# A change to a kernel

A Trainium2 kernel in Tile. Each change is traced through the code before it is run; then its result is given, and at the end why.

## The inputs

From the reference program:

~~~python
kernel_name = 'mk_seq_preln_d1_jaxref_r4_f75eec'
_drawn_inputs = setup_inputs
def setup_inputs(seed: int=0):
    np.random.seed(seed)
    _w = jnp.asarray
    def _L0_attn_setup():
        import jax, jax.numpy as jnp
        import numpy as np
        D_IN = 256
        D_OUT = 256
        key = jax.random.key(seed)
        kx, kq, kk, kv = jax.random.split(key, 4)
        x = jax.random.normal(kx, (4, 512, D_IN), dtype=jnp.float32)
        s = 1.0 / np.sqrt(D_IN)
        Wq = jax.random.uniform(kq, (D_IN, D_OUT), jnp.float32, -s, s)
        Wk = jax.random.uniform(kk, (D_IN, D_OUT), jnp.float32, -s, s)
        Wv = jax.random.uniform(kv, (D_IN, D_OUT), jnp.float32, -s, s)
        return {'x': x, 'Wq': Wq, 'Wk': Wk, 'Wv': Wv}
    _L0_attn_in = _L0_attn_setup()
    def _L0_ffn_setup():
        import jax, jax.numpy as jnp
        import numpy as np
        B, S, H = (2, 512, 256)
        E_ROUTED = 8
        TOP_K = 2
        I = 512
        key = jax.random.key(seed)
        ks = jax.random.split(key, 9)
        s = 0.02
        return {'x': jax.random.normal(ks[0], (B, S, H), dtype=jnp.float32), 'shared_gate': jax.random.normal(ks[1], (I, H), dtype=jnp.float32) * s, 'shared_up': jax.random.normal(ks[2], (I, H), dtype=jnp.float32) * s, 'shared_down': jax.random.normal(ks[3], (H, I), dtype=jnp.float32) * s, 'gate_w': jax.random.normal(ks[4], (E_ROUTED, H, I), dtype=jnp.float32) * s, 'up_w': jax.random.normal(ks[5], (E_ROUTED, H, I), dtype=jnp.float32) * s, 'down_w': jax.random.normal(ks[6], (E_ROUTED, I, H), dtype=jnp.float32) * s, 'router_w': jax.random.normal(ks[7], (E_ROUTED, H), dtype=jnp.float32) * s, 'routing_bias': jnp.zeros((E_ROUTED,), dtype=jnp.float32)}
    _L0_ffn_in = _L0_ffn_setup()
    _d = {'L0_attn_x': _L0_attn_in['x'], 'L0_attn_Wq': _L0_attn_in['Wq'], 'L0_attn_Wk': _L0_attn_in['Wk'], 'L0_attn_Wv': _L0_attn_in['Wv'], 'L0_ffn_shared_gate': _L0_ffn_in['shared_gate'], 'L0_ffn_shared_up': _L0_ffn_in['shared_up'], 'L0_ffn_shared_down': _L0_ffn_in['shared_down'], 'L0_ffn_gate_w': _L0_ffn_in['gate_w'], 'L0_ffn_up_w': _L0_ffn_in['up_w'], 'L0_ffn_down_w': _L0_ffn_in['down_w'], 'L0_ffn_router_w': _L0_ffn_in['router_w'], 'L0_ffn_routing_bias': _L0_ffn_in['routing_bias']}
    _x0 = _d['L0_attn_x']
    _d['L0_attn_x'] = jax.random.normal(jax.random.fold_in(jax.random.key(seed), 1), (8, 512, 256), dtype=_x0.dtype)
    del _x0
    return _d
def setup_inputs(seed=0):
    import zlib
    import numpy as np
    out = dict(_drawn_inputs(seed))
    spreads = {'L0_ffn_routing_bias': (0.0, 0.8)}
    factors = {'L0_ffn_gate_w': 3.398,
     'L0_ffn_up_w': 3.355,
     'L0_ffn_down_w': 3.355,
     'L0_ffn_router_w': 3.923,
     'L0_ffn_shared_gate': 2.858,
     'L0_ffn_shared_up': 2.692,
     'L0_ffn_shared_down': 2.703}
    for name, (base, spread) in spreads.items():
        noise = np.random.default_rng([zlib.crc32(name.encode()), seed]).standard_normal(out[name].shape)
        drawn = base * np.exp(spread * noise) if base else spread * noise
        out[name] = jnp.asarray(drawn.astype(out[name].dtype))
    for name, factor in factors.items():
        out[name] = (out[name] * factor).astype(out[name].dtype)
    return out
~~~

## The kernel

This version passes the check below. Parts that the changes do not touch are left out, as marked.

~~~python
from contextlib import ExitStack
from functools import partial
import concourse.bass as bass
import concourse.tile as tile
from concourse import mybir
from concourse.bass import ds, ts
from concourse.masks import make_causal_mask, make_identity, make_upper_triangular
from concourse._compat import with_exitstack
F32 = mybir.dt.float32
I32 = mybir.dt.int32
AF = mybir.ActivationFunctionType
ALU = mybir.AluOpType
AX = mybir.AxisListType
PSUM = bass.MemoryType.PSUM
DRAM = bass.MemoryType.DRAM
P = 128
EPS = 1e-5
MASKED = -1e30
SYNC = mybir.DependencyInfo(mybir.DependencyClass.Sync, mybir.DependencyReason.DATA)
IN_TABLE = "the table's entries are worked out below from counts of tokens, and lie within these bounds for any counts"
@with_exitstack
def kernel_body(
# ... lines 23 to 37 left out
):
    nc = tc.nc
    B, S, D = x.shape
    E, _, I = gate_w.shape
    TOP = 2
    NT = S // P
    ND = D // P
    NI = I // P
    NALL = B * NT
    T = B * S
    NS = (TOP * T + E * (P - 1)) // P
    OWN = T + P
    SPARE = NS - TOP * T // P
    MEAN = TOP * T // P + E // 2
    SURE = MEAN - 2
    ROWS = E * OWN + SPARE * P
    WE = 2 * ND * I + NI * D
    W = D + 2
    assert B == E, "each sequence's attention has one expert's weights loaded beside it"
    EARLY = B // 2
    LATE = range(EARLY, B - 1)
    RS = 1.0 / D ** 0.5
    assert D == 256, "the scale of the scores is a power of two, so it goes into a weight exactly"
    const = ctx.enter_context(tc.tile_pool(name="const", bufs=1))
    keep = ctx.enter_context(tc.tile_pool(name="keep", bufs=1))
    small = ctx.enter_context(tc.tile_pool(name="small", bufs=4))
    dram = ctx.enter_context(tc.tile_pool(name="dram", bufs=1, space=DRAM))
    ps_t = ctx.enter_context(tc.tile_pool(name="ps_t", bufs=2, space=PSUM))
    ps_m = ctx.enter_context(tc.tile_pool(name="ps_m", bufs=4, space=PSUM))
    ps_o = ctx.enter_context(tc.tile_pool(name="ps_o", bufs=2, space=PSUM))
    rows_h = dram.tile([ROWS, W], F32, tag="rows_h", name="rows_h")
    rows_y = dram.tile([TOP * T + P, D], F32, tag="rows_y", name="rows_y")
    x2_d = [dram.tile([P, NT, D], F32, tag=f"x2d{b}", name=f"x2d{b}") for b in range(B)]
    sh_d = {b: dram.tile([P, NT, D], F32, tag=f"shd{b}", name=f"shd{b}") for b in range(B) if b not in LATE}
    hT_d = {b: dram.tile([P, ND, S], F32, tag=f"hTd{b}", name=f"hTd{b}") for b in LATE}
    wv_sb = const.tile([P, ND, D], F32, tag="wv", name="wv_sb")
    w_qk = const.tile([P, ND, D], F32, tag="w_qk", name="w_qk")
    r_sb = const.tile([P, ND, E], F32, tag="router", name="r_sb")
    bias_sb = const.tile([P, E], F32, tag="bias", name="bias_sb")
    ident = const.tile([P, P], F32, tag="ident", name="ident")
    make_identity(nc, ident)
    causal = const.tile([P, P], F32, tag="causal", name="causal")
    make_causal_mask(nc, causal, MASKED)
    minus_half = const.tile([P, NT], F32, tag="mhalf", name="minus_half")
    nc.gpsimd.memset(minus_half, -0.5)
    before = const.tile([P, P], F32, tag="before", name="before")
    make_upper_triangular(nc, before, 1.0, diag=False)
    ones = const.tile([P, P], F32, tag="ones", name="ones")
    nc.gpsimd.memset(ones, 1.0)
    order = const.tile([P, NT, E], F32, tag="order", name="order")
    base = const.tile([P, NT, E], F32, tag="base", name="base")
# ... lines 89 to 91 left out
    steps = const.tile([P, NALL], F32, tag="steps", name="steps")
    nc.gpsimd.iota(steps, pattern=[[P, NALL]], base=0, channel_multiplier=0,
                   allow_small_or_imprecise_dtypes=True)
    slot_no = const.tile([P, NS], F32, tag="slot_no", name="slot_no")
    nc.gpsimd.iota(slot_no, pattern=[[1, NS]], base=0, channel_multiplier=0,
                   allow_small_or_imprecise_dtypes=True)
    places = const.tile([P, NALL], F32, tag="places", name="places")
    nc.gpsimd.iota(places, pattern=[[TOP * P, NALL]], base=0, channel_multiplier=TOP,
                   allow_small_or_imprecise_dtypes=True)
    zeros = const.tile([P, W], F32, tag="zeros", name="zeros")
    nc.gpsimd.memset(zeros, 0.0)
    nc.gpsimd.memset(zeros[:, D : D + 1], -1.0)
    nc.gpsimd.iota(zeros[:, D + 1 : W], pattern=[[0, 1]], base=TOP * T, channel_multiplier=1,
                   allow_small_or_imprecise_dtypes=True)
    ready = []
    w_all = keep.tile([P, E * WE], F32, tag="w_all", name="w_all")
    w_sh = keep.tile([P, WE], F32, tag="w_sh", name="w_sh")
    def load_expert(dst, g, u, d):
        gu = ND * I
        nc.sync.dma_start(out=dst[:, :gu].rearrange("p (c i) -> p c i", c=ND), in_=g.rearrange("(c p) i -> p c i", p=P))
        nc.sync.dma_start(out=dst[:, gu : 2 * gu].rearrange("p (c i) -> p c i", c=ND), in_=u.rearrange("(c p) i -> p c i", p=P))
        return nc.sync.dma_start(out=dst[:, 2 * gu :].rearrange("p (c h) -> p c h", c=NI), in_=d.rearrange("(c p) h -> p c h", p=P))
    run = keep.tile([P, NT + 1, E], F32, tag="run", name="run")
    nc.gpsimd.memset(run, 0.0)
    hots = [keep.tile([P, NALL, E], F32, tag=f"hot{r}", name=f"hot{r}") for r in range(TOP)]
    tops = [keep.tile([P, NALL], F32, tag=f"top{r}", name=f"top{r}") for r in range(TOP)]
    def stats_of(mv, src, c):
        st = small.tile([P, 6], F32, tag="bnst", name="bnst")
        nc.vector.bn_stats(out=st, in_=src)
        nc.vector.bn_aggr(out=mv[:, c, :], in_=st)
    def rstd_of(rstd, mv):
        n = rstd.shape[1]
        var = small.tile([P, n], F32, tag=f"var{n}", name="var")
        nc.vector.tensor_scalar_add(var, mv[..., 1], EPS)
        return nc.gpsimd.tensor_tensor(out=rstd, in0=var, in1=minus_half[:, :n], op=ALU.pow).ins
    def lands(dma):
        dma = dma.ins
        tc.declare_no_dep(dma, group="dispatched", reason="every token and every blank has rows of its own")
        tc.add_to_no_dep_group("dispatched", dma)
        ready.append(dma)
    def plan_tiles(plan):
        pc = ps_o.tile([P, E], F32, tag="o", name="pc")
        nc.tensor.matmul(pc, lhsT=ones, rhs=run[:, NT, :], start=True, stop=True)
        count = plan.tile([P, E], F32, tag="count", name="count")
        nc.vector.tensor_copy(count, pc)
        blank = plan.tile([P, E], I32, tag="blank", name="blank")
        nc.vector.tensor_tensor(out=blank, in0=count, in1=base[:, 0, :], op=ALU.add)
        for e in range(E):
            row = nc.sync.value_load(blank[0:1, e : e + 1])
            row = nc.s_assert_within(row, e * OWN, e * OWN + T, skip_runtime_bounds_check_because=IN_TABLE)
            lands(nc.sync.dma_start(out=rows_h[ds(row, P), :], in_=zeros))
        more = plan.tile([P, E, NALL], F32, tag="more", name="more")
        nc.vector.tensor_tensor(
            out=more, in0=count.unsqueeze(2).to_broadcast([P, E, NALL]),
            in1=steps.unsqueeze(1).to_broadcast([P, E, NALL]), op=ALU.is_gt,
        )
        tiles = plan.tile([P, E], F32, tag="tiles", name="tiles")
        nc.vector.tensor_reduce(out=tiles, in_=more, axis=AX.X, op=ALU.add)
        ends = plan.tile([P, E], F32, tag="ends", name="ends")
        nc.vector.tensor_tensor_scan(ends, ones[:, :E], tiles, 0.0, ALU.mult, ALU.add)
        by_tile = [P, NS, E]
        past = plan.tile(by_tile, F32, tag="past", name="past")
        nc.vector.tensor_tensor(
            out=past, in0=ends.unsqueeze(1).to_broadcast(by_tile),
            in1=slot_no.unsqueeze(2).to_broadcast(by_tile), op=ALU.is_le,
        )
        whose = plan.tile([P, NS], F32, tag="whose", name="whose")
        nc.vector.tensor_reduce(out=whose, in_=past, axis=AX.X, op=ALU.add)
        nc.vector.tensor_tensor(out=past, in0=past, in1=tiles.unsqueeze(1).to_broadcast(by_tile), op=ALU.mult)
        first = plan.tile([P, NS], F32, tag="first", name="first")
        nc.vector.tensor_reduce(out=first, in_=past, axis=AX.X, op=ALU.add)
        nc.vector.tensor_tensor(out=first, in0=slot_no, in1=first, op=ALU.subtract)
        nc.vector.tensor_scalar(out=first, in0=first, scalar1=float(P), scalar2=None, op0=ALU.mult)
        table = plan.tile([P, 2, NS], I32, tag="table", name="table")
        nc.vector.scalar_tensor_tensor(
            out=table[:, 0, :], in0=whose, scalar=float(OWN), in1=first, op0=ALU.mult, op1=ALU.add
        )
        nc.vector.tensor_scalar(
            out=table[:, 1, :], in0=whose, scalar1=float(E - 1), scalar2=float(WE), op0=ALU.min, op1=ALU.mult
        )
        key = plan.tile([P, NS], F32, tag="key", name="key")
        nc.vector.tensor_scalar(
            out=key, in0=whose, scalar1=-1.0, scalar2=float(E), op0=ALU.mult, op1=ALU.add
        )
        used = plan.tile([P, 1], I32, tag="used", name="used")
        nc.vector.tensor_copy(used, ends[:, E - 1 : E])
        both = plan.tile([P, NALL], F32, tag="both", name="both")
        nc.vector.tensor_tensor(out=both, in0=tops[0], in1=tops[1], op=ALU.add)
        nc.vector.reciprocal(both, both)
        for r in range(TOP):
            nc.vector.tensor_tensor(out=tops[r], in0=tops[r], in1=both, op=ALU.mult)
        return table, key, used
    with ExitStack() as first, ExitStack() as inner:
        beside = first.enter_context(tc.tile_pool(name="beside", bufs=2, side="right"))
        work = inner.enter_context(tc.tile_pool(name="work", bufs=2))
        def fold_qk():
            turned, loaded = [], []
            for n, w in (("q", wq), ("k", wk)):
                t = beside.tile([P, ND, D], F32, tag="hT", name=f"w{n}", bufs=3)
# ... lines 191 to 195 left out
            for n, t in zip("qk", loaded):
                tT = work.tile([P, ND, D], F32, tag="qT", name=f"w{n}T")
                pt = ps_t.tile([P, ND, D], F32, tag="t", name="pt")
# ... lines 199 to 204 left out
            for c in range(ND):
                pm = ps_m.tile([P, D], F32, tag="m", name="pm")
# ... lines 207 to 212 left out
        def load_x(b):
            t = work.tile([P, NT, D], F32, tag="x", name=f"x{b}", bufs=3)
            last = nc.sync.dma_start(out=t, in_=x[b].rearrange("(c p) d -> p c d", p=P))
            return t, last.ins
        def normalize(row, xb, c, mv, rstd):
            nc.vector.tensor_scalar(
                out=row, in0=xb[:, c, :],
                scalar1=mv[:, c, 0:1], scalar2=rstd[:, c : c + 1],
                op0=ALU.subtract, op1=ALU.mult,
            )
        def turned(rows, dst):
            for k in range(ND):
                pt = ps_t.tile([P, S], F32, tag="t", name="pt")
                for c in range(NT):
                    nc.tensor.transpose(pt[:, ts(c, P)], rows[c][:, ts(k, P)], ident)
                nc.scalar.copy(dst[:, k, :], pt)
        def first_norm(xb):
            mv = small.tile([P, NT, 2], F32, tag="mv", name="mv")
            for c in range(NT):
                stats_of(mv, xb[:, c, :], c)
            rstd = small.tile([P, NT], F32, tag="rstd", name="rstd")
            rstd_of(rstd, mv)
            rows = [work.tile([P, D], F32, tag="xn", name="xn", bufs=4) for c in range(NT)]
            for c in range(NT):
                normalize(rows[c], xb, c, mv, rstd)
            xT = work.tile([P, ND, S], F32, tag="xT", name="xT")
            turned(rows, xT)
            return xT
        def project_q(xT, chunks=range(ND), qT=None):
            if qT is None:
                qT = work.tile([P, ND, S], F32, tag="qT", name="qT")
            for m in chunks:
                pm = ps_m.tile([P, S], F32, tag="m", name="pm")
                for k in range(ND):
                    nc.tensor.matmul(
                        pm, lhsT=w_qk[:, k, ts(m, P)], rhs=xT[:, k, :],
                        start=(k == 0), stop=(k == ND - 1),
                    )
                nc.scalar.copy(qT[:, m, :], pm)
            return qT
        def project_v(xT):
            v = work.tile([P, NT, D], F32, tag="v", name="v")
            for c in range(NT):
                pm = ps_m.tile([P, D], F32, tag="m", name="pm")
                for k in range(ND):
                    nc.tensor.matmul(
                        pm, lhsT=xT[:, k, ts(c, P)], rhs=wv_sb[:, k, :],
                        start=(k == 0), stop=(k == ND - 1),
                    )
                nc.vector.tensor_copy(v[:, c, :], pm)
            return v
        def scores(i, qT, xT):
            n = (i + 1) * P
            sc = ps_m.tile([P, S], F32, tag="m", name="sc")
# ... lines 267 to 272 left out
            top = small.tile([P, 1], F32, tag="top", name="top")
            nc.vector.tensor_reduce(out=top, in_=sc[:, :n], axis=AX.X, op=ALU.max, negate=True)
            ex = work.tile([P, S], F32, tag="ex", name="ex")
            tot = small.tile([P, 1], F32, tag="tot", name="tot")
            nc.scalar.activation(ex[:, :n], sc[:, :n], AF.Exp, bias=top, accum_out=tot)
            inv = small.tile([P, 1], F32, tag="inv", name="inv")
            nc.vector.reciprocal(inv, tot)
            return ex, inv
        def attend(xb, i, ex, inv, v, mv, rstd, hn, meanwhile=None):
            n = (i + 1) * P
            pt = ps_t.tile([P, S], F32, tag="t", name="pt")
            for j in range(i + 1):
                nc.tensor.transpose(pt[:, ts(j, P)], ex[:, ts(j, P)], ident)
            exT = work.tile([P, S], F32, tag="exT", name="exT")
# ... lines 287 to 289 left out
            av = ps_o.tile([P, D], F32, tag="o", name="av")
# ... lines 291 to 303 left out
        def route(b, hT, hn):
            pl = ps_o.tile([P, NT, E], F32, tag="o", name="pl")
# ... lines 306 to 312 left out
            prob = small.tile(wide, F32, tag="prob", name="prob")
# ... lines 314 to 318 left out
            for r in range(TOP):
# ... lines 320 to 325 left out
                win = small.tile([P, NT], F32, tag="win", name="win")
# ... lines 327 to 335 left out
            mask = small.tile(wide, F32, tag="mask", name="mask")
# ... lines 337 to 341 left out
            pp = ps_o.tile(wide, F32, tag="o", name="pp")
            nc.tensor.matmul(pp, lhsT=before, rhs=mask, start=True, stop=False)
            nc.tensor.matmul(pp, lhsT=ones, rhs=run[:, :NT, :], start=False, stop=True)
            place = small.tile(wide, F32, tag="place", name="place")
            nc.vector.tensor_tensor(out=place, in0=pp, in1=base, op=ALU.add)
            at = small.tile([P, TOP, NT], I32, tag="at", name="at")
            for r in range(TOP):
                pick = small.tile(wide, F32, tag="pick", name="pick")
                nc.vector.tensor_tensor(out=pick, in0=place, in1=hots[r][:, here, :], op=ALU.mult)
                slot = small.tile([P, NT], F32, tag="slot", name="slot")
                nc.vector.tensor_reduce(out=slot, in_=pick, axis=AX.X, op=ALU.add)
                nc.vector.tensor_copy(at[:, r, :], slot)
            return at
        def dispatch(at, hn, c):
            for r in range(TOP):
                lands(nc.gpsimd.indirect_dma_start(
                    out=rows_h[:, :], out_offset=bass.IndirectOffsetOnAxis(ap=at[:, r, c : c + 1], axis=0),
                    in_=hn[:, c, :], in_offset=None,
                ))
        def shared_beside(b, half, hT):
# ... lines 362 to 364 left out
            hid = beside.tile([P, NI, n], F32, tag="hid", name="hid", bufs=1)
            for m in range(NI):
                pg = ps_m.tile([P, 2, n], F32, tag="m", name="pg")
# ... lines 368 to 373 left out
                sg = beside.tile([P, n], F32, tag="sg", name="sg")
# ... lines 375 to 379 left out
            for j in range(n // P):
                po = ps_o.tile([P, D], F32, tag="o", name="po")
# ... lines 382 to 386 left out
                sh = beside.tile([P, D], F32, tag="sh", name="sh")
# ... lines 388 to 392 left out
        nxt, queued = load_x(1)
        xT = first_norm(xb)
        v = project_v(xT)
        qT = project_q(xT)
        with tc.issue_after(queued):
            queued = load_expert(w_sh, sh_gate, sh_up, sh_down).ins
        waiting = []
        sc, sent = scores(0, qT, xT), None
        for b in range(B):
            ahead_x = None
            if b + 2 < B:
                with tc.issue_after(queued):
                    ahead_x, queued = load_x(b + 2)
            ahead_T = first_norm(nxt) if b + 1 < B else None
            with tc.issue_after(queued):
                queued = load_expert(w_all[:, ts(b, WE)], gate_w[b], up_w[b], down_w[b]).ins
            if b == 0:
                for s in range(SPARE):
                    with tc.issue_after(queued):
                        ready.append(nc.sync.dma_start(out=rows_h[ds(E * OWN + s * P, P), :], in_=zeros).ins)
            mv = small.tile([P, NT, 2], F32, tag="mv2", name="mv2")
            rstd = small.tile([P, NT], F32, tag="rstd2", name="rstd2")
            hn = beside.tile([P, NT, W], F32, tag="hn", name="hn")
            for i in range(NT):
                if i + 1 < NT:
                    ahead = scores(i + 1, qT, xT)
                elif ahead_T is not None:
                    qT = project_q(ahead_T, range(1))
                    rest = partial(project_q, ahead_T, range(1, ND), qT)
# ... lines 422 to 435 left out
            hT = beside.tile([P, ND, S], F32, tag="hT", name="hT", bufs=3)
# ... lines 437 to 441 left out
            else:
                waiting += [(b, 0, hT), (b, 1, hT)]
            if b + 1 < B:
                with tc.issue_after(shared_beside(*waiting.pop(0))):
                    nc.sync.dma_start(out=x2_d[b], in_=xb)
                xb, nxt, xT = nxt, ahead_x, ahead_T
# ... lines 448 to 451 left out
        table, key, used = plan_tiles(ctx.enter_context(tc.tile_pool(name="plan", bufs=1, reuse_waits="tile")))
        while waiting:
            shared_beside(*waiting.pop(0))
    sums = ctx.enter_context(tc.tile_pool(name="sums", bufs=1, side="right", reuse_waits="tile"))
    gu = ND * I
    total = {}
    hT_late = {}
    def bring(b):
        total[b] = sums.tile([P, NT, D], F32, tag=f"total{b}", name=f"total{b}")
        nc.sync.dma_start(out=total[b], in_=x2_d[b])
        if b in LATE:
            if b - EARLY < 2:
                bring_hT(b)
        else:
            sh = sums.tile([P, NT, D], F32, tag="shl", name="shl")
            nc.sync.dma_start(out=sh, in_=sh_d[b])
            nc.vector.tensor_tensor(out=total[b], in0=total[b], in1=sh, op=ALU.add)
    def bring_hT(b):
        hT_late[b] = sums.tile([P, ND, S], F32, tag="hTl", name="hTl", bufs=2)
        nc.sync.dma_start(out=hT_late[b], in_=hT_d[b])
    with tc.tile_pool(name="routed", bufs=2, reuse_waits="tile") as routed:
        last = []
        def fetch(t):
            row = nc.sync.value_load(table[0:1, 0, t : t + 1])
            row = nc.s_assert_within(row, 0, ROWS - P, skip_runtime_bounds_check_because=IN_TABLE)
            h = routed.tile([P, W], F32, tag="h", name="h", bufs=5)
            dma = nc.sync.dma_start(out=h, in_=rows_h[ds(row, P), :])
            if t == 0:
                for other in ready:
                    tc.add_manual_dep(dma.ins, other.name, SYNC, reason="every dispatched row")
            return dma.ins, h
        def turn(h, hT=None):
            pt = ps_t.tile([P, D], F32, tag="t", name="pt")
            for k in range(ND):
                nc.tensor.transpose(pt[:, ts(k, P)], h[:, ts(k, P)], ident)
            if hT is None:
                hT = routed.tile([P, D], F32, tag="hTt", name="hTt")
            nc.scalar.copy(hT, pt)
            return hT
        def expert_up(t, hT, hid=None):
            w = nc.tensor.value_load(table[0:1, 1, t : t + 1])
            w = nc.s_assert_within(w, 0, (E - 1) * WE, skip_runtime_bounds_check_because=IN_TABLE)
            pg = ps_m.tile([P, I], F32, tag="m", name="pg")
            pu = ps_m.tile([P, I], F32, tag="m", name="pu")
            for dst, off in ((pg, 0), (pu, gu)):
                for k in range(ND):
                    nc.tensor.matmul(
                        dst, lhsT=hT[:, ts(k, P)], rhs=w_all[:, ds(w + (off + k * I), I)],
                        start=(k == 0), stop=(k == ND - 1),
                    )
            sg = routed.tile([P, I], F32, tag="sgt", name="sgt")
            nc.scalar.activation(sg, pg, AF.Silu)
            if hid is None:
                hid = routed.tile([P, I], F32, tag="hidt", name="hidt")
            nc.vector.tensor_tensor(out=hid, in0=pu, in1=sg, op=ALU.mult)
            return w, hid
        def place_of(t, h, to=None):
            if to is None:
                to = routed.tile([P, 1], I32, tag="to", name="to", bufs=4)
            nc.vector.scalar_tensor_tensor(
                out=to, in0=h[:, D : D + 1], scalar=key[:, t : t + 1], in1=h[:, D + 1 : W],
                op0=ALU.is_equal, op1=ALU.add,
            )
            return to
        def turn_hidden(hid):
            pt = ps_t.tile([P, I], F32, tag="t", name="pt")
            for m in range(NI):
                nc.tensor.transpose(pt[:, ts(m, P)], hid[:, ts(m, P)], ident)
            hidT = routed.tile([P, I], F32, tag="hidT", name="hidT")
            nc.vector.tensor_copy(hidT, pt)
            return hidT
        def expert_down(to, w, hidT):
            po = ps_o.tile([P, D], F32, tag="o", name="po")
            for m in range(NI):
                nc.tensor.matmul(
                    po, lhsT=hidT[:, ts(m, P)], rhs=w_all[:, ds(w + (2 * gu + m * D), D)],
                    start=(m == 0), stop=(m == NI - 1),
                )
            y = routed.tile([P, D], F32, tag="y", name="y", bufs=3)
            nc.scalar.copy(y, po)
            nc.gpsimd.indirect_dma_start(
                out=rows_y[:, :], out_offset=bass.IndirectOffsetOnAxis(ap=to[:, 0:1], axis=0),
                in_=y, in_offset=None,
            )
        AHEAD = 3
        opening, h = fetch(0)
        rows = [h]
        with tc.issue_after(opening):
            rows += [fetch(t)[1] for t in range(1, AHEAD)]
        hT = turn(rows[0])
        pending = None
        kept_T, kept_hid, kept_to = [
            {t: routed.tile(shape, dt, tag=f"{n}{t}", name=f"{n}{t}", bufs=1) for t in range(SURE - 1, MEAN + 1)}
            for n, shape, dt in (("kT", [P, D], F32), ("khid", [P, I], F32), ("kto", [P, 1], I32))
        ]
        for t in range(SURE):
            if t + AHEAD <= MEAN:
                with tc.issue_after(opening):
                    rows.append(fetch(t + AHEAD)[1])
            if t % 8 == 7:
                with tc.issue_after(opening):
                    bring(t // 8)
            w, hid = expert_up(t, hT, kept_hid.get(t))
            to = place_of(t, rows[t], kept_to.get(t))
            hT = turn(rows[t + 1], kept_T.get(t + 1))
            if pending is not None:
                expert_down(*pending)
            pending = (to, w, turn_hidden(hid) if t + 1 < SURE else hid)
        for t in range(SURE, MEAN + 1):
            place_of(t, rows[t], kept_to[t])
        tiles = nc.values_load(
            used[0:1, 0:1], min_val=TOP * T // P, max_val=NS, skip_runtime_bounds_check_because=IN_TABLE
        )
        def go_on(t, pending):
            with tc.If(tiles > t) as another:
                to, w, hid = pending
                hidT, hT = turn_hidden(hid), kept_T[t]
                for s in range(t, NS if t == MEAN else t + 1):
                    if MEAN <= s < NS - 1:
                        rows.append(fetch(s + 1)[1])
                    now = to, w, hidT
                    w, hid = expert_up(s, hT, kept_hid.get(s))
                    to = kept_to[s] if s <= MEAN else place_of(s, rows[s])
                    if s + 1 < NS:
                        hT = turn(rows[s + 1], kept_T.get(s + 1))
                    expert_down(*now)
                    if t == MEAN:
                        hidT = turn_hidden(hid)
                if t < MEAN:
                    go_on(t + 1, (to, w, hid))
                else:
                    expert_down(to, w, hidT)
            with another.Else():
                to, w, hid = pending
                expert_down(to, w, turn_hidden(hid))
        go_on(SURE, pending)
    final = ctx.enter_context(tc.tile_pool(name="final", bufs=2, reuse_waits="tile"))
    def hidden(b, sums_between=0):
        if b not in hT_late:
            bring_hT(b)
        hT = hT_late[b]
        hid = final.tile([P, NI, S], F32, tag="hidl", name="hidl")
        for m in range(NI):
            pg = ps_m.tile([P, S], F32, tag="m", name="pg")
            pu = ps_m.tile([P, S], F32, tag="m", name="pu")
            for dst, off in ((pg, 0), (pu, gu)):
                for k in range(ND):
                    nc.tensor.matmul(
                        dst, lhsT=w_sh[:, ds(off + k * I + m * P, P)], rhs=hT[:, k, :],
                        start=(k == 0), stop=(k == ND - 1),
                    )
            sg = final.tile([P, S], F32, tag="sgl", name="sgl")
            nc.scalar.activation(sg, pg, AF.Silu)
            product = nc.vector.tensor_tensor(out=hid[:, m, :], in0=pu, in1=sg, op=ALU.mult)
            if b == LATE[0] and m == 1:
                with tc.issue_after(product.ins):
                    add_up(NT)
            add_up(sums_between)
        return hid
# ... lines 611 to 613 left out
    line = []
# ... lines 615 to 618 left out
    YL = 7
    loaded = {}
    def load_y(i):
        if i < len(line):
            b, c = line[i]
            n = b * NT + c
            loaded[i] = final.tile([P, TOP, D], F32, tag="yl", name="yl", bufs=YL)
            nc.sync.dma_start(
                out=loaded[i], in_=rows_y[ds(n * TOP * P, TOP * P), :].rearrange("(p s) d -> p s d", s=TOP)
            )
    def store(b, c):
        nc.sync.dma_start(out=out[b, ts(c, P), :], in_=total[b][:, c, :])
    def add_y(i):
        b, c = line[i]
        n = b * NT + c
        for r in range(TOP):
            nc.vector.scalar_tensor_tensor(
                out=total[b][:, c, :], in0=loaded[i][:, TOP - 1 - r, :], scalar=tops[r][:, n : n + 1],
                in1=total[b][:, c, :], op0=ALU.mult, op1=ALU.add,
            )
        load_y(i + YL)
        if b not in LATE:
            store(b, c)
    def add_up(count):
        for _ in range(count):
            if summed[0] < len(line):
                add_y(summed[0])
                summed[0] += 1
    def down(b, hid, sums_between):
        for c in range(NT):
            po = ps_o.tile([P, D], F32, tag="o", name="po")
# ... lines 650 to 655 left out
            if b != LATE[-1]:
                part = final.tile([P, D], F32, tag="part", name="part")
# ... lines 658 to 663 left out
    hid = hidden(LATE[0])
# ... lines 665 to 669 left out
        hid = ahead
def kernel(**inputs):
# ... lines 672 to 693 left out
    for name, a in laid.items():
        a = _np.ascontiguousarray(a)
        arrays[f"in_{name}_dram"] = a
        args.append(nc.dram_tensor(f"in_{name}_dram", a.shape, _mybir.dt.from_np(a.dtype), kind="ExternalInput").ap())
    out = nc.dram_tensor("out_0_dram", given["L0_attn_x"].shape, F32, kind="ExternalOutput").ap()
# ... lines 699 to 703 left out
~~~

## The check

Each version is built for the chip and then run in the instruction-level simulator with its race detector on. The run must end, and the outputs must be finite and agree with the reference within bounds. A version can fail by a data race, a semaphore race, a deadlock, NaN or inf, wrong values, a read of memory that it has not written, or a refusal by the build. The simulator fills memory that was never written with NaN and refuses most reads of bytes that still belong to an earlier tile. Tile gives a tile its slot at its first write; tiles of one tag take their slots in the order in which the code first writes them, while other ready work may be reordered; a deadlock over slots is found when the kernel is built.

## Change 1, to the kernel above

~~~diff
--- before.py
+++ after.py
@@ -48,12 +48,16 @@
     NS = (TOP * T + E * (P - 1)) // P
     OWN = T + P
     SPARE = NS - TOP * T // P
-    MEAN = TOP * T // P + E // 2
+    PAIRS = (TOP * T // P - E) // 2
+    REST = NS - 2 * PAIRS
+    MEAN = TOP * T // P + E // 2 - PAIRS
     SURE = MEAN - 2
+    END = PAIRS + REST
     ROWS = E * OWN + SPARE * P
-    WE = 2 * ND * I + NI * D
+    WD = NI * D
+    WE = 2 * ND * I + WD
     W = D + 2
-    assert B == E, "each sequence's attention has one expert's weights loaded beside it"
+    assert B == E, "each sequence's attention has one expert's down weights loaded beside it"
     EARLY = B // 2
     LATE = range(EARLY, B - 1)
     RS = 1.0 / D ** 0.5
@@ -104,13 +108,15 @@
     nc.gpsimd.iota(zeros[:, D + 1 : W], pattern=[[0, 1]], base=TOP * T, channel_multiplier=1,
                    allow_small_or_imprecise_dtypes=True)
     ready = []
-    w_all = keep.tile([P, E * WE], F32, tag="w_all", name="w_all")
+    w_down = keep.tile([P, E * WD], F32, tag="w_down", name="w_down")
     w_sh = keep.tile([P, WE], F32, tag="w_sh", name="w_sh")
     def load_expert(dst, g, u, d):
         gu = ND * I
         nc.sync.dma_start(out=dst[:, :gu].rearrange("p (c i) -> p c i", c=ND), in_=g.rearrange("(c p) i -> p c i", p=P))
         nc.sync.dma_start(out=dst[:, gu : 2 * gu].rearrange("p (c i) -> p c i", c=ND), in_=u.rearrange("(c p) i -> p c i", p=P))
-        return nc.sync.dma_start(out=dst[:, 2 * gu :].rearrange("p (c h) -> p c h", c=NI), in_=d.rearrange("(c p) h -> p c h", p=P))
+        return load_down(dst[:, 2 * gu :], d)
+    def load_down(dst, d):
+        return nc.sync.dma_start(out=dst.rearrange("p (c h) -> p c h", c=NI), in_=d.rearrange("(c p) h -> p c h", p=P))
     run = keep.tile([P, NT + 1, E], F32, tag="run", name="run")
     nc.gpsimd.memset(run, 0.0)
     hots = [keep.tile([P, NALL, E], F32, tag=f"hot{r}", name=f"hot{r}") for r in range(TOP)]
@@ -147,34 +153,58 @@
         )
         tiles = plan.tile([P, E], F32, tag="tiles", name="tiles")
         nc.vector.tensor_reduce(out=tiles, in_=more, axis=AX.X, op=ALU.add)
+        pairs = plan.tile([P, E], F32, tag="pairs", name="pairs")
+        nc.vector.tensor_reduce(out=pairs, in_=more[:, :, 1::2], axis=AX.X, op=ALU.add)
+        pair_ends = plan.tile([P, E], F32, tag="pair_ends", name="pair_ends")
+        nc.vector.tensor_tensor_scan(pair_ends, ones[:, :E], pairs, 0.0, ALU.mult, ALU.add)
+        table = plan.tile([P, 3, PAIRS + REST], I32, tag="table", name="table")
+        key = plan.tile([P, PAIRS + REST], F32, tag="key", name="key")
+        def fill(at, n, rows, ends, weight, shift=0.0):
+            past = plan.tile([P, n, E], F32, tag=f"past{n}", name="past")
+            wide = [P, n, E]
+            nc.vector.tensor_tensor(
+                out=past, in0=ends.unsqueeze(1).to_broadcast(wide),
+                in1=slot_no[:, :n].unsqueeze(2).to_broadcast(wide), op=ALU.is_le,
+            )
+            whose = plan.tile([P, n], F32, tag=f"whose{n}", name="whose")
+            nc.vector.tensor_reduce(out=whose, in_=past, axis=AX.X, op=ALU.add)
+            nc.vector.tensor_tensor(out=past, in0=past, in1=weight.unsqueeze(1).to_broadcast(wide), op=ALU.mult)
+            first = plan.tile([P, n], F32, tag=f"first{n}", name="first")
+            nc.vector.tensor_reduce(out=first, in_=past, axis=AX.X, op=ALU.add)
+            nc.vector.scalar_tensor_tensor(
+                out=first, in0=slot_no[:, :n], scalar=shift, in1=first, op0=ALU.add, op1=ALU.subtract
+            )
+            nc.vector.tensor_scalar(out=first, in0=first, scalar1=float(rows), scalar2=None, op0=ALU.mult)
+            nc.vector.scalar_tensor_tensor(
+                out=table[:, 0, ds(at, n)], in0=whose, scalar=float(OWN), in1=first, op0=ALU.mult, op1=ALU.add
+            )
+            for what, size in ((1, D), (2, WD)):
+                nc.vector.tensor_scalar(
+                    out=table[:, what, ds(at, n)], in0=whose, scalar1=float(E - 1), scalar2=float(size),
+                    op0=ALU.min, op1=ALU.mult,
+                )
+            nc.vector.tensor_scalar(
+                out=key[:, ds(at, n)], in0=whose, scalar1=-1.0, scalar2=float(E), op0=ALU.mult, op1=ALU.add
+            )
+        fill(0, PAIRS, 2 * P, pair_ends, pairs)
+        upto = plan.tile([P, E + 1], F32, tag="upto", name="upto")
+        nc.vector.memset(upto, 0.0)
+        nc.vector.tensor_scalar(
+            out=upto[:, 1:], in0=pair_ends, scalar1=float(PAIRS), scalar2=None, op0=ALU.min
+        )
+        taken = plan.tile([P, E + 1], F32, tag="taken", name="taken")
+        nc.vector.memset(taken, 0.0)
+        nc.vector.tensor_tensor(out=taken[:, :E], in0=upto[:, 1:], in1=upto[:, :E], op=ALU.subtract)
+        nc.vector.tensor_scalar(out=taken, in0=taken, scalar1=2.0, scalar2=None, op0=ALU.mult)
+        left = plan.tile([P, E], F32, tag="left", name="left")
+        nc.vector.tensor_tensor(out=left, in0=tiles, in1=taken[:, :E], op=ALU.subtract)
         ends = plan.tile([P, E], F32, tag="ends", name="ends")
-        nc.vector.tensor_tensor_scan(ends, ones[:, :E], tiles, 0.0, ALU.mult, ALU.add)
-        by_tile = [P, NS, E]
-        past = plan.tile(by_tile, F32, tag="past", name="past")
-        nc.vector.tensor_tensor(
-            out=past, in0=ends.unsqueeze(1).to_broadcast(by_tile),
-            in1=slot_no.unsqueeze(2).to_broadcast(by_tile), op=ALU.is_le,
-        )
-        whose = plan.tile([P, NS], F32, tag="whose", name="whose")
-        nc.vector.tensor_reduce(out=whose, in_=past, axis=AX.X, op=ALU.add)
-        nc.vector.tensor_tensor(out=past, in0=past, in1=tiles.unsqueeze(1).to_broadcast(by_tile), op=ALU.mult)
-        first = plan.tile([P, NS], F32, tag="first", name="first")
-        nc.vector.tensor_reduce(out=first, in_=past, axis=AX.X, op=ALU.add)
-        nc.vector.tensor_tensor(out=first, in0=slot_no, in1=first, op=ALU.subtract)
-        nc.vector.tensor_scalar(out=first, in0=first, scalar1=float(P), scalar2=None, op0=ALU.mult)
-        table = plan.tile([P, 2, NS], I32, tag="table", name="table")
-        nc.vector.scalar_tensor_tensor(
-            out=table[:, 0, :], in0=whose, scalar=float(OWN), in1=first, op0=ALU.mult, op1=ALU.add
-        )
-        nc.vector.tensor_scalar(
-            out=table[:, 1, :], in0=whose, scalar1=float(E - 1), scalar2=float(WE), op0=ALU.min, op1=ALU.mult
-        )
-        key = plan.tile([P, NS], F32, tag="key", name="key")
-        nc.vector.tensor_scalar(
-            out=key, in0=whose, scalar1=-1.0, scalar2=float(E), op0=ALU.mult, op1=ALU.add
-        )
+        nc.vector.tensor_tensor_scan(ends, ones[:, :E], left, 0.0, ALU.mult, ALU.add)
         used = plan.tile([P, 1], I32, tag="used", name="used")
         nc.vector.tensor_copy(used, ends[:, E - 1 : E])
+        weight = plan.tile([P, E], F32, tag="weight", name="weight")
+        nc.vector.tensor_tensor(out=weight, in0=tiles, in1=taken[:, 1:], op=ALU.subtract)
+        fill(PAIRS, REST, P, ends, weight, taken[:, 0:1])
         both = plan.tile([P, NALL], F32, tag="both", name="both")
         nc.vector.tensor_tensor(out=both, in0=tops[0], in1=tops[1], op=ALU.add)
         nc.vector.reciprocal(both, both)
@@ -405,7 +435,7 @@
                     ahead_x, queued = load_x(b + 2)
             ahead_T = first_norm(nxt) if b + 1 < B else None
             with tc.issue_after(queued):
-                queued = load_expert(w_all[:, ts(b, WE)], gate_w[b], up_w[b], down_w[b]).ins
+                queued = load_down(w_down[:, ts(b, WD)], down_w[b]).ins
             if b == 0:
                 for s in range(SPARE):
                     with tc.issue_after(queued):
@@ -472,44 +502,69 @@
     with tc.tile_pool(name="routed", bufs=2, reuse_waits="tile") as routed:
         last = []
         def fetch(t):
+            n = 2 if t < PAIRS else 1
             row = nc.sync.value_load(table[0:1, 0, t : t + 1])
-            row = nc.s_assert_within(row, 0, ROWS - P, skip_runtime_bounds_check_because=IN_TABLE)
-            h = routed.tile([P, W], F32, tag="h", name="h", bufs=5)
-            dma = nc.sync.dma_start(out=h, in_=rows_h[ds(row, P), :])
+            row = nc.s_assert_within(row, 0, ROWS - n * P, skip_runtime_bounds_check_because=IN_TABLE)
+            h = routed.tile([P, 2, W], F32, tag="h", name="h", bufs=4)
+            dma = nc.sync.dma_start(out=h[:, :n, :], in_=rows_h[ds(row, n * P), :].rearrange("(j p) w -> p j w", p=P))
             if t == 0:
                 for other in ready:
                     tc.add_manual_dep(dma.ins, other.name, SYNC, reason="every dispatched row")
-            return dma.ins, h
-        def turn(h, hT=None):
-            pt = ps_t.tile([P, D], F32, tag="t", name="pt")
+            e = nc.sync.value_load(table[0:1, 1, t : t + 1])
+            e = nc.s_assert_within(e, 0, (E - 1) * D, skip_runtime_bounds_check_because=IN_TABLE)
+            w = routed.tile([P, 2, ND, I], F32, tag="w", name="w", bufs=4)
+            for i, some in enumerate((gate_w, up_w)):
+                at = some.rearrange("e d i -> (e d) i")[ds(e, D), :]
+                nc.sync.dma_start(out=w[:, i], in_=at.rearrange("(c p) i -> p c i", p=P))
+            return dma.ins, (h, w)
+        def turn(t, h, hT=None):
+            n = 2 if t < PAIRS else 1
+            pt = ps_t.tile([P, ND * n * P], F32, tag="t", name="pt")
             for k in range(ND):
-                nc.tensor.transpose(pt[:, ts(k, P)], h[:, ts(k, P)], ident)
+                for j in range(n):
+                    nc.tensor.transpose(pt[:, ts(k * n + j, P)], h[:, j, ts(k, P)], ident)
             if hT is None:
-                hT = routed.tile([P, D], F32, tag="hTt", name="hTt")
-            nc.scalar.copy(hT, pt)
+                hT = routed.tile([P, 2 * D], F32, tag="hTt", name="hTt")
+            nc.scalar.copy(hT[:, : ND * n * P], pt)
             return hT
-        def expert_up(t, hT, hid=None):
-            w = nc.tensor.value_load(table[0:1, 1, t : t + 1])
-            w = nc.s_assert_within(w, 0, (E - 1) * WE, skip_runtime_bounds_check_because=IN_TABLE)
+        def down_of(t):
+            w = nc.tensor.value_load(table[0:1, 2, t : t + 1])
+            return nc.s_assert_within(w, 0, (E - 1) * WD, skip_runtime_bounds_check_because=IN_TABLE)
+        def gated(pg, pu, hid):
+            sg = routed.tile([P, I], F32, tag="sgt", name="sgt")
+            nc.scalar.activation(sg, pg, AF.Silu)
+            nc.vector.tensor_tensor(out=hid, in0=pu, in1=sg, op=ALU.mult)
+        def pair_up(w, hT):
+            hid = routed.tile([P, NI, 2 * P], F32, tag="hidp", name="hidp")
+            some = I // (2 * P)
+            for m0 in range(0, NI, some):
+                pg = ps_m.tile([P, some, 2 * P], F32, tag="m", name="pg")
+                pu = ps_m.tile([P, some, 2 * P], F32, tag="m", name="pu")
+                for i, dst in enumerate((pg, pu)):
+                    for m in range(some):
+                        for k in range(ND):
+                            nc.tensor.matmul(
+                                dst[:, m, :], lhsT=w[:, i, k, ts(m0 + m, P)],
+                                rhs=hT[:, ts(k, 2 * P)], start=(k == 0), stop=(k == ND - 1),
+                            )
+                gated(pg, pu, hid[:, m0 : m0 + some, :])
+            return hid
+        def expert_up(w, hT, hid):
             pg = ps_m.tile([P, I], F32, tag="m", name="pg")
             pu = ps_m.tile([P, I], F32, tag="m", name="pu")
-            for dst, off in ((pg, 0), (pu, gu)):
+            for i, dst in enumerate((pg, pu)):
                 for k in range(ND):
                     nc.tensor.matmul(
-                        dst, lhsT=hT[:, ts(k, P)], rhs=w_all[:, ds(w + (off + k * I), I)],
+                        dst, lhsT=hT[:, ts(k, P)], rhs=w[:, i, k, :],
                         start=(k == 0), stop=(k == ND - 1),
                     )
-            sg = routed.tile([P, I], F32, tag="sgt", name="sgt")
-            nc.scalar.activation(sg, pg, AF.Silu)
-            if hid is None:
-                hid = routed.tile([P, I], F32, tag="hidt", name="hidt")
-            nc.vector.tensor_tensor(out=hid, in0=pu, in1=sg, op=ALU.mult)
-            return w, hid
+            gated(pg, pu, hid)
         def place_of(t, h, to=None):
+            n = 2 if t < PAIRS else 1
             if to is None:
-                to = routed.tile([P, 1], I32, tag="to", name="to", bufs=4)
+                to = routed.tile([P, 2], I32, tag="to", name="to", bufs=4)
             nc.vector.scalar_tensor_tensor(
-                out=to, in0=h[:, D : D + 1], scalar=key[:, t : t + 1], in1=h[:, D + 1 : W],
+                out=to[:, :n], in0=h[:, :n, D], scalar=key[:, t : t + 1], in1=h[:, :n, D + 1],
                 op0=ALU.is_equal, op1=ALU.add,
             )
             return to
@@ -517,73 +572,85 @@
             pt = ps_t.tile([P, I], F32, tag="t", name="pt")
             for m in range(NI):
                 nc.tensor.transpose(pt[:, ts(m, P)], hid[:, ts(m, P)], ident)
-            hidT = routed.tile([P, I], F32, tag="hidT", name="hidT")
-            nc.vector.tensor_copy(hidT, pt)
+            hidT = routed.tile([P, NI, P], F32, tag="hidT", name="hidT")
+            nc.vector.tensor_copy(hidT.rearrange("p m c -> p (m c)"), pt)
             return hidT
-        def expert_down(to, w, hidT):
-            po = ps_o.tile([P, D], F32, tag="o", name="po")
-            for m in range(NI):
-                nc.tensor.matmul(
-                    po, lhsT=hidT[:, ts(m, P)], rhs=w_all[:, ds(w + (2 * gu + m * D), D)],
-                    start=(m == 0), stop=(m == NI - 1),
-                )
-            y = routed.tile([P, D], F32, tag="y", name="y", bufs=3)
-            nc.scalar.copy(y, po)
-            nc.gpsimd.indirect_dma_start(
-                out=rows_y[:, :], out_offset=bass.IndirectOffsetOnAxis(ap=to[:, 0:1], axis=0),
-                in_=y, in_offset=None,
-            )
-        AHEAD = 3
-        opening, h = fetch(0)
-        rows = [h]
+        def expert_down(to, t, hidT, n=1):
+            w = down_of(t)
+            for j in range(n):
+                po = ps_o.tile([P, D], F32, tag="o", name="po")
+                for m in range(NI):
+                    nc.tensor.matmul(
+                        po, lhsT=hidT[:, m, ts(j, P)], rhs=w_down[:, ds(w + m * D, D)],
+                        start=(m == 0), stop=(m == NI - 1),
+                    )
+                y = routed.tile([P, D], F32, tag="y", name="y", bufs=3)
+                nc.scalar.copy(y, po)
+                nc.gpsimd.indirect_dma_start(
+                    out=rows_y[:, :], out_offset=bass.IndirectOffsetOnAxis(ap=to[:, j : j + 1], axis=0),
+                    in_=y, in_offset=None,
+                )
+        AHEAD = 2
+        opening, item = fetch(0)
+        items = [item]
         with tc.issue_after(opening):
-            rows += [fetch(t)[1] for t in range(1, AHEAD)]
-        hT = turn(rows[0])
+            items += [fetch(t)[1] for t in range(1, AHEAD)]
+        hT = turn(0, items[0][0])
         pending = None
-        kept_T, kept_hid, kept_to = [
-            {t: routed.tile(shape, dt, tag=f"{n}{t}", name=f"{n}{t}", bufs=1) for t in range(SURE - 1, MEAN + 1)}
-            for n, shape, dt in (("kT", [P, D], F32), ("khid", [P, I], F32), ("kto", [P, 1], I32))
-        ]
+        kept_T = [routed.tile([P, D], F32, tag=f"kT{i}", name=f"kT{i}", bufs=1) for i in range(2)]
+        kept_hid = [routed.tile([P, I], F32, tag=f"khid{i}", name=f"khid{i}", bufs=1) for i in range(2)]
+        kept_to = {t: routed.tile([P, 2], I32, tag=f"kto{t}", name=f"kto{t}", bufs=1) for t in range(PAIRS, MEAN + 1)}
         for t in range(SURE):
             if t + AHEAD <= MEAN:
                 with tc.issue_after(opening):
-                    rows.append(fetch(t + AHEAD)[1])
-            if t % 8 == 7:
+                    items.append(fetch(t + AHEAD)[1])
+            if t % 3 == 2 and t // 3 < B:
                 with tc.issue_after(opening):
-                    bring(t // 8)
-            w, hid = expert_up(t, hT, kept_hid.get(t))
-            to = place_of(t, rows[t], kept_to.get(t))
-            hT = turn(rows[t + 1], kept_T.get(t + 1))
+                    bring(t // 3)
+            h, w = items[t]
+            if t < PAIRS:
+                hid = pair_up(w, hT)
+            else:
+                hid = kept_hid[t % 2]
+                expert_up(w, hT, hid)
+            to = place_of(t, h, kept_to.get(t))
+            hT = turn(t + 1, items[t + 1][0], kept_T[(t + 1) % 2] if t + 1 >= PAIRS else None)
             if pending is not None:
                 expert_down(*pending)
-            pending = (to, w, turn_hidden(hid) if t + 1 < SURE else hid)
+            if t < PAIRS:
+                pending = (to, t, hid, 2)
+            else:
+                pending = (to, t, turn_hidden(hid) if t + 1 < SURE else hid)
         for t in range(SURE, MEAN + 1):
-            place_of(t, rows[t], kept_to[t])
+            if t >= len(items):
+                items.append(fetch(t)[1])
+            place_of(t, items[t][0], kept_to[t])
         tiles = nc.values_load(
-            used[0:1, 0:1], min_val=TOP * T // P, max_val=NS, skip_runtime_bounds_check_because=IN_TABLE
+            used[0:1, 0:1], min_val=TOP * T // P - 2 * PAIRS, max_val=REST, skip_runtime_bounds_check_because=IN_TABLE
         )
         def go_on(t, pending):
-            with tc.If(tiles > t) as another:
-                to, w, hid = pending
-                hidT, hT = turn_hidden(hid), kept_T[t]
-                for s in range(t, NS if t == MEAN else t + 1):
-                    if MEAN <= s < NS - 1:
-                        rows.append(fetch(s + 1)[1])
-                    now = to, w, hidT
-                    w, hid = expert_up(s, hT, kept_hid.get(s))
-                    to = kept_to[s] if s <= MEAN else place_of(s, rows[s])
-                    if s + 1 < NS:
-                        hT = turn(rows[s + 1], kept_T.get(s + 1))
+            with tc.If(tiles > t - PAIRS) as another:
+                to, last, hid = pending
+                hidT = turn_hidden(hid)
+                for s in range(t, END if t == MEAN else t + 1):
+                    if MEAN <= s < END - 1:
+                        items.append(fetch(s + 1)[1])
+                    now = to, last, hidT
+                    (h, w), hid, last = items[s], kept_hid[s % 2], s
+                    expert_up(w, kept_T[s % 2], hid)
+                    to = kept_to[s] if s <= MEAN else place_of(s, h)
+                    if s + 1 < END:
+                        turn(s + 1, items[s + 1][0], kept_T[(s + 1) % 2])
                     expert_down(*now)
                     if t == MEAN:
                         hidT = turn_hidden(hid)
                 if t < MEAN:
-                    go_on(t + 1, (to, w, hid))
+                    go_on(t + 1, (to, last, hid))
                 else:
-                    expert_down(to, w, hidT)
+                    expert_down(to, last, hidT)
             with another.Else():
-                to, w, hid = pending
-                expert_down(to, w, turn_hidden(hid))
+                to, last, hid = pending
+                expert_down(to, last, turn_hidden(hid))
         go_on(SURE, pending)
     final = ctx.enter_context(tc.tile_pool(name="final", bufs=2, reuse_waits="tile"))
     def hidden(b, sums_between=0):
~~~

### Trace

1. The diff in order.
 - Constants: PAIRS, REST, MEAN, SURE, END, WD.
 - `w_all` becomes `w_down`, and `load_down` is split out of `load_expert`.
 - `plan_tiles`: `pairs`, `pair_ends`, a three-row `table`, `fill` called twice, `upto`, `taken`, `left`, `weight`.
 - Attention loop: only down weights are loaded per expert.
 - `fetch`: one or two tiles of rows, plus gate and up weights into tag `w` (4 slots); `h` drops to 4 slots.
 - `turn`, `gated`, `pair_up`, `expert_up`, `place_of`, `turn_hidden`, `expert_down`: pair forms.
 - Main loop: AHEAD 2, `kept_T` and `kept_hid` indexed by parity, `bring` every third trip, `go_on` rewritten.

2. Constants. T=4096, so TOP·T/P=64 and NS=9208//128=71. SPARE=7, PAIRS=(64-8)//2=28, REST=15, MEAN=68-28=40, SURE=38, END=43, WD=1024. Are 28 pairs always there? Pairs per expert are floor(tiles/2). Their sum is (tiles total − odd experts)/2, at least (64−8)/2=28. Yes.

3. `pairs` sums `more[:, :, 1::2]`, the odd steps 128, 384, and so on. An expert with count 300 has 3 tiles; only 300>128 holds, which gives 1 pair. That is floor(3/2).

4. First `fill(0, 28, 256, pair_ends, pairs)`. `whose` counts the experts with `pair_ends` at or below the slot, and `first` becomes slot minus earlier pairs, times 256. The row is whose·4224+first. Both tiles of a pair are used tiles, and the blanks of 128 rows begin at the expert's count, so a partial second tile is filled. No row is unwritten.

5. Second `fill`. `taken[e]` is twice the pairs consumed, and `taken[E]` stays 0 from the memset. With w experts done, `first` = slot + taken[0] − Σ(tiles[e] − taken[e+1]) over e<w, which equals slot − Σ left[e] + taken[w]. That is the right tile inside expert w, since taken[w] tiles went to pairs. For w=8 it is slot − used, the spare region. The largest is 14−8=6, row 8·4224+768=34560=ROWS−P. All spare rows are zeroed by `rows_h[ds(E * OWN + s * P, P), :]`. In bounds.

6. `used` ranges over 8 to 15, matching `min_val` 64−56 and `max_val` 15. The straight loop handles 10 rest slots while only 8 are sure. Slots 8 and 9 may be spare: `whose` is 8, weights clamp to expert 7, rows carry −1 as key against 0, and destinations are the trailing blank rows of `rows_y`. Harmless.

7. `fetch`. For t=0, n=2: `rows_h[ds(row, 256), :]` viewed `(j p) w -> p j w` gives [128,2,258], matching `h[:, :2, :]`. The weights: offset whose·256 in `(e d) i`, 256 rows, viewed [128,2,512] into `w[:, i]`. At most 7·256, within the assertion. `t == 0` still carries the dependencies on every dispatched row. `fetch(40)` is outside `issue_after`; could it precede the opening? Its `h` is first written after the earlier `h` tiles, so it cannot.

8. `turn` with n=2 writes pt columns k·2+j, 512 floats, one bank. `pair_up` reads `hT[:, ts(k, 256)]`: chunk k, both tiles. Output [128 of I, 256 tokens]; two trips of m0 (0 and 2), each with `pg` and `pu` of [128,2,256], 2 KiB, four tiles for four `ps_m` slots. Does the second group's start damage the first? The Trainium skill's PSUM page says a first matmul clears written bits of the bank, not data; group m=0 has finished both k steps before m=1 starts, so nothing accumulates afterwards.

9. `gated` in the pair case: `sg` is [128,512] while `pg` and `hid[:, m0 : m0 + some, :]` are [128,2,256]. Counts agree at 512, and traversal order is the same, so the values are right if operands are taken by their own patterns. Is an equal shape demanded? `turn_hidden` does flatten `hidT` for its copy, but no printed line shows a refusal, and the Trainium skill does not say. The rank difference remains a build risk, not a finding.

10. `expert_down` for a pair: `hidT[:, m, ts(j, P)]` is [128,128], `w_down[:, ds(w + m * D, D)]` is [128,256]; w is at most 7·1024. `to[:, j : j + 1]` is written by `place_of` with `:n` columns: n=2 for pairs, column 0 only for singles, where only column 0 is read. The operands `h[:, :n, D]` and `h[:, :n, D + 1]` are both [128,n].

11. Kept tiles. t=27: `turn(28, ...)` into kT0. t=28: reads kT0, writes khid0, turns 29 into kT1, then runs the pair's down step with n=2. t=37: khid1 pending unturned, 38 into kT0. `go_on(38)`: turns khid1, fills khid0 from kT0. s=40 reads kT0, turns 41 into kT1; s=42 reads kT0 and turns nothing, because 43 is not below END. Each overwrite follows the last reader on a tracked tile.

12. Slots of `h` and `w`. In a middle trip, t=10, items 10, 11 and 12 are live: three of four. Entering the Ifs, 37 to 40 have been written. `fetch(41)` takes the slot of 37, read only outside. `fetch(42)` would take the slot of 38, whose `w` is read inside an If. Could that release come only after the whole If, and stall the build? Then `w` 38, 39, 40, 41 hold all four slots. `expert_up(41)` does not depend on `fetch(42)`, though; as ready work it may go first and free 41, which was first written inside that block. For `h`, 38 is free already, since its turn and place are outside. No cycle follows in either reading.

13. `hidp`: pair t is live until `expert_down(t)` in trip t+1, beside t+1's tile: two slots of two, and t+2 comes after the release. `hTt` is alike.

14. `bring` runs at t=2, 5, …, 23 for b=0 to 7, once each, as needed later. `w_down` is filled for all eight experts in the attention loop. Space: `w_all` 96 KiB shrinks to 32 KiB; `w` adds 32 KiB and the pair tiles roughly 9 KiB, below the freed 64 KiB.

15. Left-out lines (attend, route, shared_beside, down) keep using `w_sh`, `tops` and `total`, which the diff leaves in their old form.

16. Weighing: the arithmetic, slots and ordering close. The riskiest new access is the dynamic pair read of `rows_h`, closed by the bound `ROWS - n * P` and by the count of 28 sure pairs. The open point is the mixed rank in `gated`, together with the slot of `w` 42. A pass is the likelier forecast, with a build refusal next.

Verdict before the run: it passes the check (chance of passing: 73 in 100).

### Result

The version deadlocked.

~~~text
DeadlockException: Deadlock detected!
Tile w_5452 (needed by I-5405, BassTileConditionalBlock from kernel.py::632) is waiting for a slot of tag 'w' (without tag= or offset=, a tile's tag is its name) of pool 'routed' (bufs=4); only 3 of that tag's slots are held (by w_5282, w_5324, w_5361), but this control-flow block can't start until as many are free as its body uses.
If the tiles on a line above must be live at the same time, raise bufs= for their tag or give some of them another tag.
  line 766, in kernel: with _tile.TileContext(nc) as tc:
~~~

## Trying a fix

The message names tag `w` of pool `routed`: three slots are held, by w_5282, w_5324 and w_5361, and the block that needs w_5452 lacks free slots. Items 38, 39 and 40 are fetched before the Ifs, and `expert_up` reads their weights only inside, so those three tiles stay held across the outermost block. Its innermost body fetches 41 and then, at s=41, 42 before `expert_up` reads 41. The demand is 3 + 2 = 5 against `bufs=4`. Step 12 asked about this release but wrongly let the block start with one slot free. The change's per-item `w` fetch set it off. A repair must supply a fifth slot; that also keeps the fetch ahead of use, unlike moving the fetch. Tag `h` needs 2 + 2, since item 38 is turned outside, so its four suffice.

~~~diff
--- before.py
+++ after.py
@@ -513,5 +513,5 @@
             e = nc.sync.value_load(table[0:1, 1, t : t + 1])
             e = nc.s_assert_within(e, 0, (E - 1) * D, skip_runtime_bounds_check_because=IN_TABLE)
-            w = routed.tile([P, 2, ND, I], F32, tag="w", name="w", bufs=4)
+            w = routed.tile([P, 2, ND, I], F32, tag="w", name="w", bufs=5)
             for i, some in enumerate((gate_w, up_w)):
                 at = some.rearrange("e d i -> (e d) i")[ds(e, D), :]
~~~

With five slots, three held tiles leave two free, enough for items 41 and 42 whether the block counts distinct tiles or its peak. The extra slot costs 8 KiB per partition, within what `w_down` freed: 64 KiB less 40 for `w` and roughly 9 for the pair tiles. Tag `h` has no slack at 2 + 2 of 4. A race or wrong value that the deadlock hid is the remaining risk, since nothing has run yet. Chance of passing: 77 in 100.

The patched version passed the check.

The run confirms that five slots of `w` end the deadlock and that four slots of `h` suffice; nothing was run on a chip. The patch cures the fault at the cost of 8 KiB per partition. The message names no items, so the link from its held tiles to items 38, 39 and 40 is read from the code. The sentence above that a repair must supply a fifth slot goes too far. The message also offers giving some of the tiles another tag. That repair was not run.

## Why change 1 failed

The message gives the deciding rule: this control-flow block can't start until as many slots of tag `w` are free as its body uses, which here means slots beyond those that its own tiles already hold. Tiles fetched before the block and last read inside it cannot free a slot for its start. Before the change no weights took slots of `routed`: they lay in `w_all`. Only `h` was fetched across the Ifs, with two tiles held, two more in the body, and five slots. What the body uses is not simply all that it makes: the outermost body makes more than two `hidT` tiles, and the patched version builds with two slots for them.

On a chip. The build stops while the instructions are being ordered, so no program exists and nothing reaches a chip.

The trace in hindsight. Step 12 reached the place and closed it wrongly. It counted that `w` 38, 39, 40 and 41 "hold all four slots", then argued that `expert_up(41)` "may go first and free 41". That let the block begin with one slot free. The body fetches both 41 and 42, so it asks for two.

The printed code held the count. The rule that a block waits at its start for the slots its body uses is printed only in the message. Step 16 then wrote that the slots and ordering close, which is false for `w`; it named the slot of `w` 42 as an open point but ranked it below a pass.

The trace's other open point, the mixed rank in `gated`, still stands in the patched version, which passed, so it was not a fault in the check.

To carry over. When a change gives a tag tiles that are fetched before a conditional block but last read inside it, add those still held to all the tiles of that tag that the block's body fetches, inner blocks included, and to be safe keep the sum within `bufs`, without counting on a later read to go first.
